# A change to a kernel

A Trainium2 kernel in Tile. Each change is traced through the code before it is run; then its result is given, and at the end why.

## The inputs

The reference program's inputs, by name, type and shape:

~~~text
x: float32 [128, 64, 256]
adj: float32 [64, 64]
L0_gnn_Wg0: float32 [256, 256]
L0_gnn_bg0: float32 [256]
L0_gnn_Wg1: float32 [256, 256]
L0_gnn_bg1: float32 [256]
L0_gnn_Wih: float32 [4, 1024, 256]
L0_gnn_Whh: float32 [4, 1024, 256]
L0_gnn_bih: float32 [4, 1024]
L0_gnn_bhh: float32 [4, 1024]
L1_gnn_W1: float32 [512, 256]
L1_gnn_b1: float32 [512]
L1_gnn_g1: float32 [512]
L1_gnn_be1: float32 [512]
L1_gnn_W2: float32 [256, 512]
L1_gnn_b2: float32 [256]
L1_gnn_g2: float32 [256]
L1_gnn_be2: float32 [256]
L2_gnn_W_lin: float32 [256, 256]
L2_gnn_W_val: float32 [256, 256]
L2_gnn_a: float32 [4, 64]
L2_gnn_W_out: float32 [256, 256]
L2_gnn_src: int32 [512]
L2_gnn_dst: int32 [512]
L3_gnn_W1: float32 [256, 128]
L3_gnn_b1: float32 [128]
L3_gnn_W2: float32 [128, 256]
L3_gnn_b2: float32 [256]
~~~

## The kernel

This version passes the check below. Parts that the changes do not touch are left out, as marked.

~~~python
from contextlib import ExitStack
import concourse.bass as bass
import concourse.tile as tile
from concourse import mybir
from concourse._compat import with_exitstack
F32 = mybir.dt.float32
I32 = mybir.dt.int32
AF = mybir.ActivationFunctionType
ALU = mybir.AluOpType
AX = mybir.AxisListType
PSUM = bass.MemoryType.PSUM
N = 64
NB = 128
D = 256
P = 128
E = 512
NT = NB * N // P
EPS = 2.0 ** -24
SAFMIN = 2.0 ** -126
BIG = 1.0e4
LEAF = 16
QL_FIRST = 32
QL_CHUNK = 16
QL_ROUNDS = 28
# ... lines 25 to 47 left out
def const_array():
    import numpy as np
    blocks = _const_blocks()
    at, pos = 0, {}
    for k, v in blocks.items():
        pos[k] = (at, v.shape[1])
        at += v.shape[1]
    return np.concatenate(list(blocks.values()), axis=1), pos
CONST_POS = const_array()[1]
CONST_COLS = sum(w for _, w in CONST_POS.values())
def u(ap):
    return ap.bitcast(I32)
class Eigh:
    def __init__(self, tc, keep, tmp, psum, consts, ident, ones):
        self.tc, self.nc = tc, tc.nc
        self.keep, self.tmp, self.psum = keep, tmp, psum
        self.ident, self.ones = ident[:N, :N], ones[:N, :N]
        self.consts = consts
        self.junk = keep.tile([N, N], F32, tag="junk", name="junk")
    def c(self, name):
        at, w = CONST_POS[name]
        return self.consts[:, at : at + w]
    def t(self, tag, w=1, bufs=None):
        return self.tmp.tile([N, w], F32, tag=tag, name=tag, bufs=bufs)
    def ps(self, w=N, rows=N):
        return self.psum.tile([P, 512], F32, tag="eps", name="eps")[:rows, :w]
    def tt(self, o, a, b, op):
        self.nc.vector.tensor_tensor(o, a, b, op)
    def mul(self, o, a, b):
        self.tt(o, a, b, ALU.mult)
    def ts(self, o, a, s1, op0, s2=None, op1=ALU.bypass):
        if s2 is None:
            self.nc.vector.tensor_scalar(o, a, s1, None, op0)
        else:
            self.nc.vector.tensor_scalar(o, a, s1, s2, op0, op1)
    def stt(self, o, a, s, b, op0, op1):
        self.nc.vector.scalar_tensor_tensor(o, a, s, b, op0, op1)
    def dot(self, acc, a, b):
        w = a.free_size()
        self.nc.vector.tensor_tensor_reduce(
            out=self.junk[:, :w], in0=a, in1=b, scale=1.0, scalar=0.0,
            op0=ALU.mult, op1=ALU.add, accum_out=acc,
        )
    def put(self, o, mask, data):
        self.nc.vector.copy_predicated(o, u(mask), data)
    def copy(self, o, a):
        self.nc.vector.tensor_copy(o, a)
    def recip(self, o, a):
        self.nc.vector.reciprocal(o, a)
    def mm(self, o, lhsT, rhs):
        self.nc.tensor.matmul(o, lhsT, rhs, start=True, stop=True)
    def twice_sqrt(self, o, h):
        w = h.free_size()
        s, r = self.t("sq_s", w), self.t("sq_r", w)
        self.nc.scalar.activation(s, h, AF.Sqrt)
        self.recip(r, s)
        if w == 1:
            self.stt(o, h, r, s, ALU.mult, ALU.add)
        else:
            self.mul(r, h, r)
            self.tt(o, r, s, ALU.add)
    def abs(self, o, a):
        self.stt(o, a, -1.0, a, ALU.mult, ALU.max)
    def half_sign(self, o, a):
        self.ts(o, a, 0.0, ALU.is_ge, 0.5, ALU.subtract)
    def rows_of(self, o, col, n):
        dg, ps = self.t("dg", N), self.ps(n)
        self.ts(dg[:, :n], self.c(f"diag{n}"), col, ALU.mult)
        self.mm(ps, self.c(f"same{n}"), dg[:, :n])
        self.copy(o, ps)
    def blocks(self, o, x, n, masks):
        for g in range(N // n):
            self.ts(o[:, g * n : (g + 1) * n], x, masks[:, g : g + 1], ALU.mult)
    def transposed(self, o, x):
        ps = self.ps()
        self.nc.tensor.transpose(ps, x, self.ident)
        self.copy(o, ps)
# ... lines 125 to 165 left out
        last, ps = self.t("x"), self.ps(1)
# ... lines 167 to 173 left out
        self.nc.vector.tensor_reduce(m1, drow, AX.X, ALU.max, apply_absolute_value=True)
# ... lines 175 to 186 left out
        for o, src in ((d16, drow), (e16, e)):
# ... lines 188 to 194 left out
        dr, er = self.t("dr", LEAF), self.t("er", LEAF)
# ... lines 196 to 205 left out
    def ql_first(self, d, e, neg, l):
        L = LEAF
        ad, e2, dd, act = (self.t(k, L) for k in ("ad", "e2", "dd", "act"))
        iota = self.c("iota")[:, :L]
# ... lines 210 to 218 left out
    def ql_step(self, d, e, Z, flip, neg):
        L = LEAF
        iota = self.c("iota")[:, :L]
        T = self.t
# ... lines 223 to 248 left out
        dl, dn, dm, el = (T(k) for k in ("dl", "dn", "dm", "el"))
# ... lines 250 to 316 left out
        a, c, x1, x2, sm, df, rt, r1, r2 = (
            T(k) for k in ("va", "vc", "vx1", "vx2", "vsm", "vdf", "vrt", "vr1", "vr2")
        )
# ... lines 320 to 341 left out
        cc, ct, same, one = (T(k) for k in ("vcc", "vct", "vsame", "vone"))
# ... lines 343 to 387 left out
    def leaf_ql(self, d, e, Z, flip):
        tc, nc = self.tc, self.nc
        neg = self.keep.tile([N, LEAF], F32, tag="neg", name="neg")
        left = self.keep.tile([1, 1], I32, tag="left", name="left")
        def unfinished(at_most):
            l, ps = self.t("l"), self.ps(1, 1)
            self.ql_first(d, e, neg, l)
            self.ts(l, l, 50.0, ALU.is_lt)
            self.mm(ps, self.ones[:, 0:1], l)
            self.nc.vector.tensor_scalar(left, ps, 0.5, float(at_most), ALU.is_gt, ALU.mult)
            return nc.values_load(left[0:1, 0:1], min_val=0, max_val=at_most)
# ... lines 399 to 405 left out
    def merge(self, n, Qbd, dcol, erow, Qout, lam):
        T, nc = self.t, self.nc
        diag, same = self.c(f"diag{n}"), self.c(f"same{n}")
        iota = self.c("iota")[:, :n]
# ... lines 410 to 421 left out
        drow, rank, cmp, eq = T("drow", N)[:, :n], T("rank"), T("cmp", N)[:, :n], T("eq", N)[:, :n]
# ... lines 423 to 432 left out
        ps = self.ps(n)
# ... lines 434 to 436 left out
        QT = T("mQT", N)
        self.transposed(QT, Qbd)
        ps = self.ps(n)
# ... lines 440 to 446 left out
        ps = self.ps(n)
# ... lines 448 to 450 left out
        self.nc.vector.tensor_reduce(m1, ds, AX.X, ALU.max, apply_absolute_value=True)
# ... lines 452 to 517 left out
        dcE, kc, nk = T("dcE", bufs=1), T("kc", bufs=1), T("nk")
# ... lines 519 to 531 left out
        both = T("both", N, bufs=1)[:, :n]
# ... lines 533 to 537 left out
        mid, den, sm, ng = T("mid"), T("den", N)[:, :n], T("smr"), T("ng")
        lo, hw, org = T("lo", bufs=1), T("hw", bufs=1), T("org", bufs=1)
        def below(o, at):
            self.ts(den, dd, at, ALU.subtract)
            self.recip(den, den)
            self.dot(sm, den, zk)
            self.ts(o, sm, rho, ALU.mult, -1.0, ALU.is_lt)
# ... lines 545 to 558 left out
        for _ in range(80):
# ... lines 560 to 569 left out
        DT = T("DT", N)[:, :n]
        self.block_transpose(DT, delta, n)
        num, dn = T("num", N)[:, :n], T("dnm", N)[:, :n]
# ... lines 573 to 607 left out
        S = T("S", N)[:, :n]
# ... lines 609 to 612 left out
        ps = self.ps(n)
        self.mm(ps, bt, S)
        self.copy(Qout, ps)
    def block_transpose(self, o, x, n):
        if n == 32:
            self.nc.vector.transpose(o, x)
        else:
            self.transposed(o, x)
    def run(self, A, U, UT):
        k = self.keep
        QT = k.tile([N, 2, N], F32, tag="QT", name="QT")
        e = k.tile([N, N], F32, tag="e", name="e")
        dcol = k.tile([N, 1], F32, tag="dcol", name="dcol")
        d16 = k.tile([N, LEAF], F32, tag="d16", name="d16")
        e16 = k.tile([N, LEAF], F32, tag="e16", name="e16")
        Z = k.tile([N, LEAF], F32, tag="Z", name="Z")
        flip = k.tile([N, 1], F32, tag="flip", name="flip")
# ... lines 630 to 633 left out
        bd = k.tile([N, N], F32, tag="qbd", name="qbd")
        Q32 = k.tile([N, 32], F32, tag="q32", name="q32")
        Q64 = k.tile([N, 2, N], F32, tag="q64", name="q64")
        lam = k.tile([N, 1], F32, tag="lam", name="lam")
        lam2 = k.tile([N, 1], F32, tag="lam2", name="lam2")
# ... lines 639 to 649 left out
def inv_sqrt(nc, pool, o, h):
    s = pool.tile(list(h.shape), F32, tag="is_s", name="is_s")
    r = pool.tile(list(h.shape), F32, tag="is_r", name="is_r")
    nc.scalar.activation(s, h, AF.Sqrt)
    nc.vector.reciprocal(r, s)
    nc.vector.tensor_tensor(r, r, h, ALU.mult)
    nc.vector.tensor_tensor(r, r, s, ALU.add)
    nc.vector.reciprocal(r, r)
    nc.vector.tensor_scalar(o, r, 2.0, None, ALU.mult)
class Norm:
    def __init__(self, nc, pool, X, n):
        self.nc, self.pool, self.X, self.n = nc, pool, X, n
        self.todo = []
    def add(self, t, src):
        nc = self.nc
        if not self.todo:
            self.mv = self.pool.tile([P, self.n, 2], F32, tag="ln_mv", name="ln_mv")
        st = self.pool.tile([P, 6], F32, tag="ln_st", name="ln_st")
        nc.vector.tensor_tensor(self.X[:, t, :], src, self.X[:, t, :], ALU.add)
        nc.vector.bn_stats(st, self.X[:, t, :])
        nc.vector.bn_aggr(self.mv[:, len(self.todo), :], st)
        self.todo.append(t)
        if len(self.todo) == self.n:
            self.flush()
    def flush(self):
        nc, n = self.nc, len(self.todo)
        v = self.pool.tile([P, self.n], F32, tag="ln_v", name="ln_v")
        rs = self.pool.tile([P, self.n], F32, tag="ln_rs", name="ln_rs")
        nc.vector.tensor_scalar(v[:, :n], self.mv[:, :n, 1], 1e-5, None, ALU.add)
        inv_sqrt(nc, self.pool, rs[:, :n], v[:, :n])
        for k, t in enumerate(self.todo):
            x = self.X[:, t, :]
            nc.vector.tensor_scalar(x, x, self.mv[:, k, 0:1], rs[:, k : k + 1], ALU.subtract, ALU.mult)
        self.todo = []
@with_exitstack
def tile_adj_resnorm(ctx: ExitStack, tc: tile.TileContext, I: dict, out: bass.AP, layers: int = 4):
    nc = tc.nc
    v, s, te = nc.vector, nc.scalar, nc.tensor
    const = ctx.enter_context(tc.tile_pool(name="const", bufs=1))
    def load(name, shape, src, eng=nc.sync, dtype=F32):
        t = const.tile(shape, dtype, tag=name, name=name)
        eng.dma_start(t, src)
        return t
    ident = load("ident", [P, P], I["ident"])
    cst = load("cst", [N, CONST_COLS], I["consts"])
    bda = const.tile([P, P], F32, tag="bda", name="bda")
    v.memset(bda, 0.0)
    for b in range(2):
        nc.sync.dma_start(bda[b * N : (b + 1) * N, b * N : (b + 1) * N], I["adjT"])
    X = const.tile([P, NT, D], F32, tag="X", name="X")
    xt = I["x"].rearrange("(t b) n d -> (b n) t d", b=2)
    for g in range(8):
        (nc.sync if g % 2 else nc.gpsimd).dma_start(X[:, 8 * g : 8 * g + 8, :], xt[:, 8 * g : 8 * g + 8, :])
    adj = load("adj", [N, N], I["adj"], s)
    kio = lambda w: w.rearrange("(k p) f -> p k f", p=P)
    wg0 = load("wg0", [P, 2, D], kio(I["Wg0"]), s)
    wg1 = load("wg1", [P, 2, D], kio(I["Wg1"]), s)
    bg0 = load("bg0", [1, D], I["bg0"], s)
    bg1 = load("bg1", [1, D], I["bg1"], s)
    ones = const.tile([P, P], F32, tag="ones", name="ones")
    v.memset(ones, 1.0)
    bdah = const.tile([P, P], F32, tag="bdah", name="bdah")
    bdu = const.tile([P, P], F32, tag="bdu", name="bdu")
    bdut = const.tile([P, P], F32, tag="bdut", name="bdut")
    rsrow = const.tile([1, 4, P], F32, tag="rsrow", name="rsrow")
    with tc.tile_pool(name="ek", bufs=1) as ek, tc.tile_pool(name="et", bufs=2) as et, tc.tile_pool(
        name="eps", bufs=6, space=PSUM
    ) as eps:
        def col(tag):
            return ek.tile([P, 1], F32, tag=tag, name=tag)
        def psum(rows, w):
            return eps.tile([P, 512], F32, tag="eps", name="eps")[:rows, :w]
        cs_, deg, dg, jk = col("cs_"), col("deg"), col("dg"), ek.tile([P, P], F32, tag="jk", name="jk")
        v.tensor_reduce(cs_, bda, AX.X, ALU.add)
        ps = psum(P, 1)
        te.matmul(ps, bda, ones[:, 0:1], start=True, stop=True)
        v.tensor_tensor(deg, ps, cs_, ALU.add)
        v.tensor_tensor(jk, bda, ident, ALU.mult)
        v.tensor_reduce(dg, jk, AX.X, ALU.add)
        v.tensor_tensor(deg, deg, dg, ALU.subtract)
        ps = psum(1, P)
        te.matmul(ps, ones[:, 0:1], bda, start=True, stop=True)
        for k in range(4):
            v.tensor_copy(rsrow[:, k, :], ps)
        deg1, dinv, dv = col("deg1"), col("dinv"), ek.tile([P, P], F32, tag="dv_", name="dv_")
        v.tensor_scalar(deg1, deg, 1.0, None, ALU.add)
        inv_sqrt(nc, et, dinv, deg1)
        v.tensor_scalar(dv, ident, dinv, None, ALU.mult)
        ps = psum(P, P)
        te.matmul(ps, ones, dv, start=True, stop=True)
        v.tensor_tensor(jk, bda, ident, ALU.add)
        v.scalar_tensor_tensor(bdah, jk, dinv, ps, ALU.mult, ALU.mult)
        dpos, A = col("dpos"), ek.tile([N, N], F32, tag="A", name="A")
        v.tensor_scalar(dpos, deg, 0.0, None, ALU.is_gt)
        v.tensor_scalar(deg1, deg, 1e-30, None, ALU.max)
        inv_sqrt(nc, et, dinv, deg1)
        v.tensor_tensor(dinv, dinv, dpos, ALU.mult)
        v.tensor_scalar(dv, ident, dinv, None, ALU.mult)
        dr = psum(N, N)
        te.matmul(dr, ones[:N, :N], dv[:N, :N], start=True, stop=True)
        ps = psum(N, N)
        te.transpose(ps, adj, ident[:N, :N])
        v.tensor_tensor(A, adj, ps, ALU.add)
        v.tensor_scalar(jk[:N, :N], ident[:N, :N], deg[:N], None, ALU.mult)
        v.scalar_tensor_tensor(A, A, -0.5, jk[:N, :N], ALU.mult, ALU.add)
        v.scalar_tensor_tensor(A, A, dinv[:N], dr, ALU.mult, ALU.mult)
        U = ek.tile([P, N], F32, tag="U", name="U")
        UT = ek.tile([P, N], F32, tag="UT", name="UT")
        if layers > 3:
            Eigh(tc, ek, et, eps, cst, ident, ones).run(A, U, UT)
            for bd, m in ((bdu, U), (bdut, UT)):
                v.memset(bd, 0.0)
                for b in range(2):
                    r = slice(b * N, (b + 1) * N)
                    v.tensor_copy(bd[r, r], m[r, :])
    with tc.tile_pool(name="lw", bufs=1) as lw, tc.tile_pool(name="l0", bufs=1) as l0, tc.tile_pool(
        name="l0s", bufs=2
    ) as sm, tc.tile_pool(name="l0p", bufs=8, space=PSUM) as pp:
        G = 4 * D
        wih = lw.tile([P, 4, 2, G], F32, tag="wih", name="wih")
        whh = lw.tile([P, 3, 2, G], F32, tag="whh", name="whh")
        for p in range(4):
            nc.sync.dma_start(wih[:, p], kio(I["WihT"][p]))
            if p:
                nc.gpsimd.dma_start(whh[:, p - 1], kio(I["WhhT"][p]))
        bl = lw.tile([P, 4, 8], F32, tag="bl", name="bl")
        bh = lw.tile([P, 4, 8], F32, tag="bh", name="bh")
# ... lines 777 to 779 left out
        TG, BG = 8, 16
        W = TG * P
        ln = Norm(nc, sm, X, TG)
        for g in range(NT // TG):
            axT = l0.tile([P, 2, W], F32, tag="ay", name="axT")
            for k in range(2):
                for q in range(2):
                    ps = pp.tile([P, 512], F32, tag="ps", name="ps")
                    for j in range(4):
                        te.matmul(ps[:, j * P : (j + 1) * P], X[:, g * TG + q * 4 + j, k * P : (k + 1) * P],
                                  bda, start=True, stop=True)
                    v.tensor_copy(axT[:, k, q * 512 : (q + 1) * 512], ps)
            h1 = l0.tile([P, 2, W], F32, tag="h1", name="h1")
            for c in range(2):
                for q in range(2):
                    ps = pp.tile([P, 512], F32, tag="ps", name="ps")
                    for k in range(2):
                        te.matmul(ps, wg0[:, k, c * P : (c + 1) * P], axT[:, k, q * 512 : (q + 1) * 512],
                                  start=(k == 0), stop=False)
                    te.matmul(ps, bg0[:, c * P : (c + 1) * P], rsrow.rearrange("o a b -> o (a b)"),
                              start=False, stop=True)
                    s.activation(h1[:, c, q * 512 : (q + 1) * 512], ps, AF.Relu)
            y2 = l0.tile([P, TG, D], F32, tag="ay", name="y2")
            for j in range(TG):
                ps = pp.tile([P, 512], F32, tag="ps", name="ps")[:, :D]
# ... lines 805 to 808 left out
            H = l0.tile([P, 2, W], F32, tag="H", name="H", bufs=2)
            for c in range(2):
                for q in range(2):
                    ps = pp.tile([P, 512], F32, tag="ps", name="ps")
# ... lines 813 to 817 left out
            for p in range(1, 5):
                nw = N // p
                nb = 8 if p == 1 else BG
                for b0 in range(0, BG, nb):
                    M = nb * nw
                    def at(c, k):
                        return Hb[:, c, b0 : b0 + nb, k : k + (nw - 1) * p + 1 : p]
                    cst_ = l0.tile([P, 2, 512], F32, tag="lc", name="lc", bufs=2)
                    hst = None
                    for k in range(p):
                        gates = {}
                        for gt in (0, 1, 3, 2):
                            if gt == 1 and k == 0:
                                continue
                            gates[gt] = l0.tile([P, 2, 512], F32, tag="gate", name="gate", bufs=6)
                            for c in range(2):
                                o = gt * 2 + c
                                ps = pp.tile([P, 512], F32, tag="ps", name="ps")[:, :M]
# ... lines 836 to 853 left out
                        if k < p - 1:
                            hst = l0.tile([P, 2, 512], F32, tag="lh", name="lh", bufs=2)
                            v.tensor_tensor(hst[:, :, :M], go, gg, ALU.mult)
                        else:
                            for c in range(2):
                                bw = lambda a: a[:, c, :].rearrange("p (b w) -> p b w", b=nb)
                                v.tensor_tensor(at(c, k), bw(go), bw(gg), ALU.mult)
            for j in range(TG):
                ps = pp.tile([P, 512], F32, tag="ps", name="ps")[:, :D]
                for c in range(2):
                    te.transpose(ps[:, c * P : (c + 1) * P], H[:, c, j * P : (j + 1) * P], ident)
                ln.add(g * TG + j, ps)
    def finish():
        nc.sync.dma_start(out.rearrange("(t b) n d -> (b n) t d", b=2), X)
    if layers == 1:
        return finish()
    with tc.tile_pool(name="l1w", bufs=1) as lw, tc.tile_pool(name="l1s", bufs=2) as sm, tc.tile_pool(
        name="l1p", bufs=6, space=PSUM
    ) as pp:
        def lload(name, shape, src, eng=nc.sync):
            t = lw.tile(shape, F32, tag=name, name=name)
            eng.dma_start(t, src)
            return t
        w1 = lload("w1", [P, 2, 512], kio(I["W1T"]))
        w2 = lload("w2", [P, 4, D], kio(I["W2T"]))
        vec1 = lload("vec1", [P, 3, 4], I["vec1"], s)
        vec2 = lload("vec2", [P, 3, 2], I["vec2"], s)
        NQ = NT // 4
        AT = lw.tile([P, 2, NT * P], F32, tag="AT", name="AT")
        st1 = lw.tile([P, 4, NQ, 6], F32, tag="st1", name="st1")
        st2 = lw.tile([P, 2, NQ, 6], F32, tag="st2", name="st2")
        def first(c, q):
            ps = pp.tile([P, 512], F32, tag="ps", name="ps")
            for k in range(2):
                te.matmul(ps, w1[:, k, c * P : (c + 1) * P], AT[:, k, q * 512 : (q + 1) * 512],
                          start=(k == 0), stop=(k == 1))
            return ps
        def affine(tag, st, vec, n):
            mv = sm.tile([P, n, 2], F32, tag=tag + "mv", name=tag + "mv")
            for c in range(n):
                v.bn_aggr(mv[:, c, :], st[:, c].rearrange("p q k -> p (q k)"))
            sc = lw.tile([P, n], F32, tag=tag + "sc", name=tag + "sc")
            sh = lw.tile([P, n], F32, tag=tag + "sh", name=tag + "sh")
            t = sm.tile([P, n], F32, tag=tag + "t", name=tag + "t")
            v.tensor_scalar(t, mv[:, :, 1], 1e-5, None, ALU.add)
            inv_sqrt(nc, sm, sc, t)
            v.tensor_tensor(sc, sc, vec[:, 1, :], ALU.mult)
            v.tensor_tensor(t, mv[:, :, 0], vec[:, 0, :], ALU.add)
            v.tensor_tensor(t, vec[:, 0, :], t, ALU.subtract)
            v.tensor_tensor(t, t, sc, ALU.mult)
            v.tensor_tensor(sh, t, vec[:, 2, :], ALU.add)
            return sc, sh
        for q in range(NQ):
            for k in range(2):
                ps = pp.tile([P, 512], F32, tag="ps", name="ps")
                for j in range(4):
                    te.matmul(ps[:, j * P : (j + 1) * P], X[:, q * 4 + j, k * P : (k + 1) * P], bdah,
                              start=True, stop=True)
                s.copy(AT[:, k, q * 512 : (q + 1) * 512], ps)
            for c in range(4):
                v.bn_stats(st1[:, c, q, :], first(c, q))
        sc1, sh1 = affine("n1", st1, vec1, 4)
        for q in range(NQ):
            h = sm.tile([P, 4, 512], F32, tag="h", name="h")
            for c in range(4):
                s.activation(h[:, c, :], first(c, q), AF.Relu, bias=sh1[:, c : c + 1], scale=sc1[:, c : c + 1])
            for c in range(2):
                ps = pp.tile([P, 512], F32, tag="ps", name="ps")
# ... lines 922 to 925 left out
        sc2, sh2 = affine("n2", st2, vec2, 2)
        ln = Norm(nc, sm, X, 8)
        for q in range(NQ):
            y = sm.tile([P, 2, 512], F32, tag="y", name="y")
            for c in range(2):
                s.activation(y[:, c, :], AT[:, c, q * 512 : (q + 1) * 512], AF.Identity,
                             bias=sh2[:, c : c + 1], scale=sc2[:, c : c + 1])
            for j in range(4):
                ps = pp.tile([P, 512], F32, tag="ps", name="ps")[:, :D]
                for c in range(2):
                    te.transpose(ps[:, c * P : (c + 1) * P], y[:, c, j * P : (j + 1) * P], ident)
                ln.add(q * 4 + j, ps)
    if layers == 2:
        return finish()
    with tc.tile_pool(name="l2w", bufs=1) as lw, tc.tile_pool(name="l2s", bufs=2) as sm, tc.tile_pool(
        name="l2p", bufs=2, space=PSUM
    ) as pp:
        pmod = lw.tile([P, 1], F32, tag="pmod", name="pmod")
        s.dma_start(pmod, I["pmod"])
        heads = lw.tile([P, P], F32, tag="heads", name="heads")
        s.dma_start(heads, I["heads"])
        acol = lw.tile([P, 2], F32, tag="acol", name="acol")
        s.dma_start(acol, I["acol"])
        wqv = lw.tile([P, 2, 2 * D], F32, tag="wqv", name="wqv")
        nc.sync.dma_start(wqv, kio(I["WqvT"]))
        wo = lw.tile([P, 2, D], F32, tag="wo", name="wo")
        nc.sync.dma_start(wo, kio(I["WoT"]))
        ei = lw.tile([P, 2, E], I32, tag="ei", name="ei")
        for k, name in enumerate(("src", "dst")):
            nc.gpsimd.dma_start(ei[:, k, :], I[name].partition_broadcast(P))
        ef = lw.tile([P, 2, E], F32, tag="ef", name="ef")
        v.tensor_copy(ef, ei)
        OS = lw.tile([P, E], F32, tag="OS", name="OS")
        OD = lw.tile([P, E], F32, tag="OD", name="OD")
        v.tensor_scalar(OS, ef[:, 0, :], pmod, None, ALU.is_equal)
        v.tensor_scalar(OD, ef[:, 1, :], pmod, None, ALU.is_equal)
        GG = lw.tile([P, E], F32, tag="GG", name="GG")
        v.tensor_tensor(GG, OS, OD, ALU.add)
        de = lw.tile([P, 4], I32, tag="de", name="de")
        nc.gpsimd.dma_start(de, I["dcols"])
        def_ = lw.tile([P, 4], F32, tag="def", name="def")
        v.tensor_copy(def_, de)
        iot = lw.tile([P, N], F32, tag="iot", name="iot")
        nc.gpsimd.dma_start(iot, I["iota"])
        ED = lw.tile([P, 4, N], F32, tag="ED", name="ED")
        for k in range(4):
            v.tensor_scalar(ED[:, k, :], iot, def_[:, k : k + 1], None, ALU.is_equal)
        ps = pp.tile([P, 512], F32, tag="s", name="s", bufs=1)
        te.matmul(ps[:N, :], adj, OS[:N, :], start=True, stop=True)
        pick = lw.tile([N, E], F32, tag="pick", name="pick")
        v.tensor_tensor(pick, ps[:N, :], OD[:N, :], ALU.mult)
        ps = pp.tile([P, 512], F32, tag="s", name="s", bufs=1)
        te.matmul(ps, ones[:N, :], pick, start=True, stop=True)
        mk = lw.tile([P, E], F32, tag="mk", name="mk")
        lg = lw.tile([P, E], F32, tag="lg", name="lg")
        v.tensor_scalar(mk, ps, 1e-8, None, ALU.add)
        s.activation(lg, mk, AF.Ln)
        v.tensor_tensor(lg, lg, OS, ALU.mult)
        v.tensor_scalar(mk, OS, 1.0, 1e30, ALU.subtract, ALU.mult)
        v.tensor_tensor(mk, mk, lg, ALU.add)
        ab = lw.tile([P, 2, P], F32, tag="ab", name="ab")
        for c in range(2):
            v.tensor_scalar(ab[:, c, :], heads, acol[:, c : c + 1], None, ALU.mult)
        ln = Norm(nc, sm, X, 4)
        for t in range(NT):
            ps = pp.tile([P, 512], F32, tag="m", name="m", bufs=3)
            for c in range(2):
                te.transpose(ps[:, c * P : (c + 1) * P], X[:, t, c * P : (c + 1) * P], ident)
            xT = sm.tile([P, 2, P], F32, tag="xT", name="xT")
            v.tensor_copy(xT.rearrange("p c n -> p (c n)"), ps[:, :D])
            ps = pp.tile([P, 512], F32, tag="m", name="m", bufs=3)
            for c in range(2):
                te.matmul(ps, xT[:, c, :], wqv[:, c, :], start=(c == 0), stop=(c == 1))
            xqv = sm.tile([P, 512], F32, tag="xqv", name="xqv")
            s.copy(xqv, ps)
            yT = sm.tile([P, 2, P], F32, tag="yT", name="yT")
            for b in range(2):
                r = slice(b * N, (b + 1) * N)
                pm = pp.tile([P, 512], F32, tag="m", name="m", bufs=3)
                for c in range(2):
                    pl = pp.tile([P, 512], F32, tag="l", name="l", bufs=2)
                    te.matmul(pl, xqv[r, c * P : (c + 1) * P], GG[r, :], start=True, stop=True)
                    xs = sm.tile([P, E], F32, tag="xs", name="xs", bufs=3)
                    s.copy(xs, pl)
                    v.scalar_tensor_tensor(xs, pl, 0.2, xs, ALU.mult, ALU.max)
                    pss = pp.tile([P, 512], F32, tag="s", name="s", bufs=1)
                    te.matmul(pss, ab[:, c, :], xs, start=True, stop=True)
                    sc = sm.tile([P, E], F32, tag="sc", name="sc", bufs=3)
                    mx, dn = (sm.tile([P, 1], F32, tag=k, name=k, bufs=4) for k in ("mx", "dn"))
                    v.tensor_tensor_reduce(out=sc, in0=pss, in1=mk, scale=1.0, scalar=-3e38,
                                           op0=ALU.add, op1=ALU.max, accum_out=mx)
                    v.tensor_scalar(mx, mx, -1e29, -1.0, ALU.max, ALU.mult)
                    s.activation(sc, sc, AF.Exp, bias=mx, accum_out=dn)
                    v.tensor_scalar(dn, dn, 1e-30, None, ALU.max)
                    v.reciprocal(dn, dn)
                    dr = sm.tile([P, P], F32, tag="dr", name="dr", bufs=3)
                    v.tensor_scalar(dr, ident, dn, None, ALU.mult)
                    pt = pp.tile([P, 512], F32, tag="t", name="t", bufs=2)
                    for k in range(4):
                        te.matmul(pt[:, k * P : (k + 1) * P], sc[:, k * P : (k + 1) * P], dr, start=True, stop=True)
                    at = sm.tile([P, 512], F32, tag="at", name="at", bufs=3)
                    (v.tensor_copy if c else s.copy)(at, pt)
                    for k in range(4):
                        te.matmul(pm[r, c * P : (c + 1) * P], ED[:, k, :], at[:, k * P : (k + 1) * P],
                                  start=(k == 0), stop=(k == 3))
                mt = sm.tile([P, D], F32, tag="mt", name="mt")
                v.tensor_copy(mt[r, :], pm[r, :D])
                py = pp.tile([P, 512], F32, tag="m", name="m", bufs=3)
                for h in range(4):
                    te.matmul(py[(h % 2) * N : (h % 2 + 1) * N, (h // 2) * N : (h // 2 + 1) * N],
                              xqv[r, D + h * N : D + (h + 1) * N], mt[r, h * N : (h + 1) * N], start=True, stop=True)
                v.tensor_copy(yT[:, :, r], py[:, :P].rearrange("p (c n) -> p c n", c=2))
            po = pp.tile([P, 512], F32, tag="m", name="m", bufs=3)[:, :D]
            for c in range(2):
                te.matmul(po, yT[:, c, :], wo[:, c, :], start=(c == 0), stop=(c == 1))
            ln.add(t, po)
    if layers == 3:
        return finish()
    with tc.tile_pool(name="l3w", bufs=1) as lw, tc.tile_pool(name="l3s", bufs=2) as sm, tc.tile_pool(
        name="l3p", bufs=8, space=PSUM
    ) as pp:
        w1 = lw.tile([P, 2, P], F32, tag="w31", name="w31")
        nc.sync.dma_start(w1, kio(I["W31"]))
        w2 = lw.tile([P, D], F32, tag="w32", name="w32")
        nc.sync.dma_start(w2, I["W32"])
        b1 = lw.tile([P, 1], F32, tag="b31", name="b31")
        s.dma_start(b1, I["b31"])
        b2 = lw.tile([1, D], F32, tag="b32", name="b32")
        s.dma_start(b2, I["b32"])
        ln = Norm(nc, sm, X, 4)
        ov = out.rearrange("(t b) n d -> (b n) t d", b=2)
        for q in range(NT // 4):
            ag = sm.tile([P, 2, 512], F32, tag="ag", name="ag")
            for k in range(2):
                ps = pp.tile([P, 512], F32, tag="ps", name="ps")
                for j in range(4):
                    te.matmul(ps[:, j * P : (j + 1) * P], X[:, q * 4 + j, k * P : (k + 1) * P], bdu,
                              start=True, stop=True)
                v.tensor_copy(ag[:, k, :], ps)
            ps = pp.tile([P, 512], F32, tag="ps", name="ps")
            for k in range(2):
                te.matmul(ps, w1[:, k, :], ag[:, k, :], start=(k == 0), stop=(k == 1))
            h = sm.tile([P, 512], F32, tag="h3", name="h3")
            s.activation(h, ps, AF.Relu, bias=b1)
            for j in range(4):
                ps = pp.tile([P, 512], F32, tag="ps", name="ps")[:, :D]
                te.matmul(ps, h[:, j * P : (j + 1) * P], w2, start=True, stop=False)
                te.matmul(ps, ones[0:1, :], b2, start=False, stop=True)
                y = sm.tile([P, D], F32, tag="y3", name="y3")
                s.copy(y, ps)
                ps = pp.tile([P, 512], F32, tag="ps", name="ps")[:, :D]
                te.matmul(ps, bdut, y, start=True, stop=True)
                ln.add(q * 4 + j, ps)
            nc.sync.dma_start(ov[:, q * 4 : q * 4 + 4, :], X[:, q * 4 : q * 4 + 4, :])
def host_arrays(i):
    import numpy as np
    L0, L1, L2, L3 = ("L0_gnn_", "L1_gnn_", "L2_gnn_", "L3_gnn_")
    i = {k: np.asarray(a) for k, a in i.items()}
    cols = lambda a: a.reshape(-1, P).T
    swap = lambda a: a.transpose(0, 2, 1)
    pp = np.arange(P)
    a = {
        "x": i["x"],
        "adj": i["adj"],
        "adjT": i["adj"].T,
        "Wg0": i[L0 + "Wg0"],
        "Wg1": i[L0 + "Wg1"],
# ... lines 1093 to 1101 left out
        "vec2": np.stack([cols(i[L1 + k]) for k in ("b2", "g2", "be2")], 1),
        "WqvT": np.concatenate([i[L2 + "W_lin"].T, i[L2 + "W_val"].T], 1),
        "WoT": i[L2 + "W_out"].T,
        "acol": cols(i[L2 + "a"]),
        "src": i[L2 + "src"],
        "dst": i[L2 + "dst"],
        "dcols": cols(i[L2 + "dst"]),
        "W31": i[L3 + "W1"],
        "W32": i[L3 + "W2"],
        "b31": i[L3 + "b1"][:, None],
        "b32": i[L3 + "b2"][None],
        "consts": const_array()[0],
        "ident": np.eye(P, dtype=np.float32),
        "pmod": (pp % N).astype(np.float32)[:, None],
        "iota": np.broadcast_to(np.arange(N, dtype=np.float32), (P, N)),
        "heads": (pp[:, None] // N == pp[None, :] // N).astype(np.float32),
    }
    return {k: np.ascontiguousarray(x) for k, x in a.items()}
def kernel(**inputs):
    import concourse.bacc as _bacc
    from concourse.bass_utils import run_bass_kernel_spmd as _run
    nc = _bacc.Bacc("TRN2", target_bir_lowering=False, num_devices=1)
    arrays = {f"in_{k}_dram": a for k, a in host_arrays(inputs).items()}
    aps = {
        k[3:-5]: nc.dram_tensor(k, a.shape, mybir.dt.from_np(a.dtype), kind="ExternalInput").ap()
        for k, a in arrays.items()
    }
    out = nc.dram_tensor("out_0_dram", (NB, N, D), F32, kind="ExternalOutput").ap()
# ... lines 1130 to 1134 left out
~~~

## The check

Each version is built for the chip and then run in the instruction-level simulator with its race detector on. The run must end, and the outputs must be finite and agree with the reference within bounds. A version can fail by a data race, a semaphore race, a deadlock, NaN or inf, wrong values, a read of memory that it has not written, or a refusal by the build. The simulator fills memory that was never written with NaN and refuses most reads of bytes that still belong to an earlier tile. Tile gives a tile its slot at its first write; tiles of one tag take their slots in the order in which the code first writes them, while other ready work may be reordered; a deadlock over slots is found when the kernel is built.

## Change 1, to the kernel above

~~~diff
--- before.py
+++ after.py
@@ -708,6 +708,81 @@
     bg1 = load("bg1", [1, D], I["bg1"], s)
     ones = const.tile([P, P], F32, tag="ones", name="ones")
     v.memset(ones, 1.0)
+    EDGE = (("GG", E), ("lg", E), ("kp", E + 1), ("br", E + 1), ("ES", 4 * N), ("ED", 4 * N))
+    WE = sum(w for _, w in EDGE)
+    dram = ctx.enter_context(tc.tile_pool(name="dram", bufs=1, space=bass.MemoryType.DRAM))
+    edge_d = dram.tile([P, WE], F32, tag="edge_d", name="edge_d")
+    def edge_tables(t):
+        at, o = 0, {}
+        for name, w in EDGE:
+            o[name] = t[:, at : at + w]
+            at += w
+        return [o[k] for k in ("GG", "lg", "kp", "br")] + [o[k].rearrange("p (k n) -> p k n", n=N) for k in ("ES", "ED")]
+    with tc.tile_pool(name="gk", bufs=1) as gk, tc.tile_pool(name="gp", bufs=2, space=PSUM) as gp:
+        def gt_(tag, shape, dtype=F32, bufs=None):
+            return gk.tile(shape, dtype, tag=tag, name=tag, bufs=bufs)
+        edge_s = gt_("edge_s", [P, WE])
+        GG, lg, kp, br, ES, ED = edge_tables(edge_s)
+        pmod = gt_("pmod", [P, 1])
+        s.dma_start(pmod, I["pmod"])
+        iot = gt_("iot", [P, N])
+        nc.gpsimd.dma_start(iot, I["iota"])
+        ei, ef = gt_("ei", [P, 2, E], I32), gt_("ef", [P, 2, E])
+        for k, name in enumerate(("src", "dst")):
+            nc.gpsimd.dma_start(ei[:, k, :], I[name].partition_broadcast(P))
+        v.tensor_copy(ef, ei)
+        ec, ecf = gt_("ec", [P, 2, 4], I32), gt_("ecf", [P, 2, 4])
+        for k, name in enumerate(("src", "dst")):
+            nc.gpsimd.dma_start(ec[:, k, :], I[name].rearrange("(k p) -> p k", p=P))
+        v.tensor_copy(ecf, ec)
+        it, itf = gt_("it", [P, E], I32), gt_("itf", [P, E])
+        nc.gpsimd.iota(it, pattern=[[1, E]], base=0, channel_multiplier=0)
+        v.tensor_copy(itf, it)
+        ic, icf = gt_("ic", [P, 4], I32), gt_("icf", [P, 4])
+        nc.gpsimd.iota(ic, pattern=[[P, 4]], base=0, channel_multiplier=1)
+        v.tensor_copy(icf, ic)
+        kr, kc, cmp, rank = gt_("kr", [P, E]), gt_("kc", [P, 4]), gt_("cmp_", [P, E]), gt_("rank_", [P, 4])
+        v.scalar_tensor_tensor(kr, ef[:, 0, :], float(E), itf, ALU.mult, ALU.add)
+        v.scalar_tensor_tensor(kc, ecf[:, 0, :], float(E), icf, ALU.mult, ALU.add)
+        PM = gt_("PM", [P, 4, E])
+        for k in range(4):
+            v.tensor_scalar(cmp, kr, kc[:, k : k + 1], None, ALU.is_lt)
+            v.tensor_reduce(rank[:, k : k + 1], cmp, AX.X, ALU.add)
+            v.tensor_scalar(PM[:, k, :], itf, rank[:, k : k + 1], None, ALU.is_equal)
+        row = [gt_(f"row{w}", [P, E]) for w in range(2)]
+        for w in range(2):
+            ps = gp.tile([P, 512], F32, tag="gp", name="gp")
+            for k in range(4):
+                lb = gt_("lb", [P, P], bufs=2)
+                v.tensor_scalar(lb, ones, ecf[:, w, k : k + 1], None, ALU.mult)
+                te.matmul(ps, lb, PM[:, k, :], start=(k == 0), stop=(k == 3))
+            v.tensor_copy(row[w], ps)
+        sc_ = gt_("sc_", [P, 4, 2])
+        ps = gp.tile([P, 512], F32, tag="gp", name="gp")
+        for j in range(4):
+            for k in range(4):
+                te.matmul(ps[:, 2 * j : 2 * j + 2], PM[:, k, j * P : (j + 1) * P], ecf[:, :, k],
+                          start=(k == 0), stop=(k == 3))
+        v.tensor_copy(sc_.rearrange("p k w -> p (k w)"), ps[:, :8])
+        for k in range(4):
+            for w, o in enumerate((ES, ED)):
+                v.tensor_scalar(o[:, k, :], iot, sc_[:, k, w : w + 1], None, ALU.is_equal)
+        v.memset(kp, 0.0)
+        v.tensor_tensor(kp[:, 1:E], row[0][:, 1:], row[0][:, : E - 1], ALU.is_equal)
+        v.tensor_scalar(br, kp, 1.0, 1e30, ALU.subtract, ALU.mult)
+        OS, OD = gt_("OS", [P, E]), gt_("OD", [P, E])
+        v.tensor_scalar(OS, row[0], pmod, None, ALU.is_equal)
+        v.tensor_scalar(OD, row[1], pmod, None, ALU.is_equal)
+        v.tensor_tensor(GG, OS, OD, ALU.add)
+        ps = gp.tile([P, 512], F32, tag="gp", name="gp")
+        te.matmul(ps[:N, :], adj, OS[:N, :], start=True, stop=True)
+        pick = gt_("pick", [N, E])
+        v.tensor_tensor(pick, ps[:N, :], OD[:N, :], ALU.mult)
+        ps = gp.tile([P, 512], F32, tag="gp", name="gp")
+        te.matmul(ps, ones[:N, :], pick, start=True, stop=True)
+        v.tensor_scalar(cmp, ps, 1e-8, None, ALU.add)
+        s.activation(lg, cmp, AF.Ln)
+        nc.sync.dma_start(edge_d, edge_s)
     bdah = const.tile([P, P], F32, tag="bdah", name="bdah")
     bdu = const.tile([P, P], F32, tag="bdu", name="bdu")
     bdut = const.tile([P, P], F32, tag="bdut", name="bdut")
@@ -937,108 +1012,143 @@
                 ln.add(q * 4 + j, ps)
     if layers == 2:
         return finish()
+    HB = NB // 2
+    HT = NT // 2
     with tc.tile_pool(name="l2w", bufs=1) as lw, tc.tile_pool(name="l2s", bufs=2) as sm, tc.tile_pool(
-        name="l2p", bufs=2, space=PSUM
-    ) as pp:
-        pmod = lw.tile([P, 1], F32, tag="pmod", name="pmod")
-        s.dma_start(pmod, I["pmod"])
+        name="l2p", bufs=3, space=PSUM
+    ) as pp, tc.tile_pool(name="l2g", bufs=3, space=PSUM) as pg, tc.tile_pool(name="l2c", bufs=2, space=PSUM) as pc:
+        edge_s = lw.tile([P, WE], F32, tag="edge_s", name="edge_s")
+        nc.sync.dma_start(edge_s, edge_d)
+        GG, lg, kp, br, ES, ED = edge_tables(edge_s)
         heads = lw.tile([P, P], F32, tag="heads", name="heads")
         s.dma_start(heads, I["heads"])
         acol = lw.tile([P, 2], F32, tag="acol", name="acol")
         s.dma_start(acol, I["acol"])
-        wqv = lw.tile([P, 2, 2 * D], F32, tag="wqv", name="wqv")
-        nc.sync.dma_start(wqv, kio(I["WqvT"]))
+        wq = lw.tile([P, 2, D + 4], F32, tag="wq", name="wq")
+        wv = lw.tile([P, 2, D], F32, tag="wv", name="wv")
+        nc.sync.dma_start(wq[:, :, :D], kio(I["WqvT"])[:, :, :D])
+        nc.sync.dma_start(wv, kio(I["WqvT"])[:, :, D:])
         wo = lw.tile([P, 2, D], F32, tag="wo", name="wo")
         nc.sync.dma_start(wo, kio(I["WoT"]))
-        ei = lw.tile([P, 2, E], I32, tag="ei", name="ei")
-        for k, name in enumerate(("src", "dst")):
-            nc.gpsimd.dma_start(ei[:, k, :], I[name].partition_broadcast(P))
-        ef = lw.tile([P, 2, E], F32, tag="ef", name="ef")
-        v.tensor_copy(ef, ei)
-        OS = lw.tile([P, E], F32, tag="OS", name="OS")
-        OD = lw.tile([P, E], F32, tag="OD", name="OD")
-        v.tensor_scalar(OS, ef[:, 0, :], pmod, None, ALU.is_equal)
-        v.tensor_scalar(OD, ef[:, 1, :], pmod, None, ALU.is_equal)
-        GG = lw.tile([P, E], F32, tag="GG", name="GG")
-        v.tensor_tensor(GG, OS, OD, ALU.add)
-        de = lw.tile([P, 4], I32, tag="de", name="de")
-        nc.gpsimd.dma_start(de, I["dcols"])
-        def_ = lw.tile([P, 4], F32, tag="def", name="def")
-        v.tensor_copy(def_, de)
-        iot = lw.tile([P, N], F32, tag="iot", name="iot")
-        nc.gpsimd.dma_start(iot, I["iota"])
-        ED = lw.tile([P, 4, N], F32, tag="ED", name="ED")
-        for k in range(4):
-            v.tensor_scalar(ED[:, k, :], iot, def_[:, k : k + 1], None, ALU.is_equal)
-        ps = pp.tile([P, 512], F32, tag="s", name="s", bufs=1)
-        te.matmul(ps[:N, :], adj, OS[:N, :], start=True, stop=True)
-        pick = lw.tile([N, E], F32, tag="pick", name="pick")
-        v.tensor_tensor(pick, ps[:N, :], OD[:N, :], ALU.mult)
-        ps = pp.tile([P, 512], F32, tag="s", name="s", bufs=1)
-        te.matmul(ps, ones[:N, :], pick, start=True, stop=True)
-        mk = lw.tile([P, E], F32, tag="mk", name="mk")
-        lg = lw.tile([P, E], F32, tag="lg", name="lg")
-        v.tensor_scalar(mk, ps, 1e-8, None, ALU.add)
-        s.activation(lg, mk, AF.Ln)
-        v.tensor_tensor(lg, lg, OS, ALU.mult)
-        v.tensor_scalar(mk, OS, 1.0, 1e30, ALU.subtract, ALU.mult)
-        v.tensor_tensor(mk, mk, lg, ALU.add)
-        ab = lw.tile([P, 2, P], F32, tag="ab", name="ab")
+        ah = lw.tile([P, 2, 2], F32, tag="ah", name="ah")
         for c in range(2):
-            v.tensor_scalar(ab[:, c, :], heads, acol[:, c : c + 1], None, ALU.mult)
+            for h in range(2):
+                v.tensor_scalar(ah[:, c, h : h + 1], heads[:, h * N : h * N + 1], acol[:, c : c + 1], 0.2,
+                                ALU.mult, ALU.mult)
+        ps = pp.tile([P, 512], F32, tag="m", name="m")
+        for k in range(2):
+            for c in range(2):
+                te.transpose(ps[:, (k * 2 + c) * P : (k * 2 + c + 1) * P], wq[:, k, c * P : (c + 1) * P], ident)
+        wqt = lw.tile([P, 512], F32, tag="wqt", name="wqt")
+        v.tensor_copy(wqt, ps)
+        ps = pp.tile([P, 512], F32, tag="m", name="m")
+        for k in range(2):
+            for c in range(2):
+                te.matmul(ps[:, k * 4 + c * 2 : k * 4 + c * 2 + 2], wqt[:, (k * 2 + c) * P : (k * 2 + c + 1) * P],
+                          ah[:, c, :], start=True, stop=True)
+        for k in range(2):
+            v.tensor_copy(wq[:, k, D:], ps[:, k * 4 : k * 4 + 4])
+        az = lw.tile([P, 2, 3 * N], F32, tag="az", name="az")
+        v.memset(az, 0.0)
+        for c in range(2):
+            for h in range(2):
+                v.tensor_scalar(az[:, c, (h + 1) * N - 1 : (h + 1) * N], ah[:, c, h : h + 1], 4.0, None, ALU.mult)
+        QB = [lw.tile([P, 2, 2, HB], F32, tag=f"QB{k}", name=f"QB{k}") for k in range(2)]
+        for q in QB:
+            v.memset(q, 0.0)
+        M2 = lw.tile([P, 4, HT, N], F32, tag="M2", name="M2")
         ln = Norm(nc, sm, X, 4)
-        for t in range(NT):
-            ps = pp.tile([P, 512], F32, tag="m", name="m", bufs=3)
+        kf, kb, bf, bb = kp[:, :E], kp[:, 1:], br[:, :E], br[:, 1:]
+        def scores(half):
+            xv = []
+            sc = [pc.tile([P, 512], F32, tag="sc", name="sc") for _ in range(2)]
+            for tt in range(HT):
+                t = half * HT + tt
+                ps = pp.tile([P, 512], F32, tag="m", name="m")
+                for c in range(2):
+                    te.transpose(ps[:, c * P : (c + 1) * P], X[:, t, c * P : (c + 1) * P], ident)
+                xT = sm.tile([P, 2, P], F32, tag="xT", name="xT")
+                v.tensor_copy(xT.rearrange("p c n -> p (c n)"), ps[:, :D])
+                pq = pp.tile([P, 512], F32, tag="m", name="m")[:, : D + 4]
+                pv = pp.tile([P, 512], F32, tag="m", name="m")[:, :D]
+                for c in range(2):
+                    te.matmul(pq, xT[:, c, :], wq[:, c, :], start=(c == 0), stop=(c == 1))
+                    te.matmul(pv, xT[:, c, :], wv[:, c, :], start=(c == 0), stop=(c == 1))
+                xq = sm.tile([P, D + 4], F32, tag="xq", name="xq", bufs=3)
+                s.copy(xq, pq)
+                xv.append(sm.tile([P, D], F32, tag="xv", name="xv", bufs=HT + 8))
+                v.tensor_copy(xv[-1], pv)
+                for b in range(2):
+                    r = slice(b * N, (b + 1) * N)
+                    v.tensor_copy(QB[half][r, :, :, 2 * tt + b], xq[r, D:].rearrange("p (c h) -> p c h", c=2))
+                for c in range(2):
+                    pl = [pg.tile([P, 512], F32, tag="l", name="l") for _ in range(2)]
+                    for b in range(2):
+                        r = slice(b * N, (b + 1) * N)
+                        te.matmul(pl[b], xq[r, c * P : (c + 1) * P], GG[r, :], start=True, stop=True)
+                    for b in range(2):
+                        hb = 2 * tt + b
+                        xs = sm.tile([P, E], F32, tag="xs", name="xs", bufs=4)
+                        if b == 0 or tt % 4:
+                            s.activation(xs, pl[b], AF.Relu)
+                        else:
+                            v.tensor_scalar(xs, pl[b], 0.0, None, ALU.max)
+                        te.matmul(sc[c], az[:, c, N - 1 - hb : 3 * N - 1 - hb], xs, start=(hb == 0), stop=False)
             for c in range(2):
-                te.transpose(ps[:, c * P : (c + 1) * P], X[:, t, c * P : (c + 1) * P], ident)
-            xT = sm.tile([P, 2, P], F32, tag="xT", name="xT")
-            v.tensor_copy(xT.rearrange("p c n -> p (c n)"), ps[:, :D])
-            ps = pp.tile([P, 512], F32, tag="m", name="m", bufs=3)
+                te.matmul(sc[c], QB[half][:, c].rearrange("p h b -> p (h b)"), GG, start=False, stop=True)
+            return sc, xv
+        def softmax(sc):
+            at = sm.tile([P, 4, 2, 2, HB], F32, tag="at", name="at", bufs=1)
             for c in range(2):
-                te.matmul(ps, xT[:, c, :], wqv[:, c, :], start=(c == 0), stop=(c == 1))
-            xqv = sm.tile([P, 512], F32, tag="xqv", name="xqv")
-            s.copy(xqv, ps)
-            yT = sm.tile([P, 2, P], F32, tag="yT", name="yT")
-            for b in range(2):
-                r = slice(b * N, (b + 1) * N)
-                pm = pp.tile([P, 512], F32, tag="m", name="m", bufs=3)
-                for c in range(2):
-                    pl = pp.tile([P, 512], F32, tag="l", name="l", bufs=2)
-                    te.matmul(pl, xqv[r, c * P : (c + 1) * P], GG[r, :], start=True, stop=True)
-                    xs = sm.tile([P, E], F32, tag="xs", name="xs", bufs=3)
-                    s.copy(xs, pl)
-                    v.scalar_tensor_tensor(xs, pl, 0.2, xs, ALU.mult, ALU.max)
-                    pss = pp.tile([P, 512], F32, tag="s", name="s", bufs=1)
-                    te.matmul(pss, ab[:, c, :], xs, start=True, stop=True)
-                    sc = sm.tile([P, E], F32, tag="sc", name="sc", bufs=3)
-                    mx, dn = (sm.tile([P, 1], F32, tag=k, name=k, bufs=4) for k in ("mx", "dn"))
-                    v.tensor_tensor_reduce(out=sc, in0=pss, in1=mk, scale=1.0, scalar=-3e38,
-                                           op0=ALU.add, op1=ALU.max, accum_out=mx)
-                    v.tensor_scalar(mx, mx, -1e29, -1.0, ALU.max, ALU.mult)
-                    s.activation(sc, sc, AF.Exp, bias=mx, accum_out=dn)
-                    v.tensor_scalar(dn, dn, 1e-30, None, ALU.max)
-                    v.reciprocal(dn, dn)
-                    dr = sm.tile([P, P], F32, tag="dr", name="dr", bufs=3)
-                    v.tensor_scalar(dr, ident, dn, None, ALU.mult)
-                    pt = pp.tile([P, 512], F32, tag="t", name="t", bufs=2)
+                e = sm.tile([P, E], F32, tag="se", name="se")
+                f = sm.tile([P, E], F32, tag="sf", name="sf")
+                v.tensor_tensor(e, sc[c], lg, ALU.add)
+                v.tensor_tensor_scan(f, bf, e, -1e30, ALU.add, ALU.max)
+                v.tensor_tensor_scan(f[:, ::-1], bb[:, ::-1], f[:, ::-1], -1e30, ALU.add, ALU.max)
+                v.tensor_tensor(e, e, f, ALU.subtract)
+                s.activation(e, e, AF.Exp)
+                v.tensor_tensor_scan(f, kf, e, 0.0, ALU.mult, ALU.add)
+                v.tensor_tensor_scan(f[:, ::-1], kb[:, ::-1], f[:, ::-1], 0.0, ALU.mult, ALU.max)
+                v.reciprocal(f, f)
+                v.tensor_tensor(e, e, f, ALU.mult)
+                ps = pg.tile([P, 512], F32, tag="l", name="l")
+                for k in range(4):
+                    te.transpose(ps[:, k * P : (k + 1) * P], e[:, k * P : (k + 1) * P], ident)
+                s.copy(at[:, :, c], ps.rearrange("p (k h b) -> p k h b", k=4, h=2))
+            return at
+        def weights(at):
+            av = at.rearrange("p k c h (t b) -> p k (c h) t b", b=2)
+            for s0 in range(0, N, 4):
+                ps = pg.tile([P, 512], F32, tag="l", name="l")
+                for i in range(4):
+                    so = sm.tile([P, 4, N], F32, tag="so", name="so", bufs=4)
+                    nc.gpsimd.tensor_tensor(so, ED, ES[:, :, s0 + i : s0 + i + 1].to_broadcast([P, 4, N]), ALU.mult)
                     for k in range(4):
-                        te.matmul(pt[:, k * P : (k + 1) * P], sc[:, k * P : (k + 1) * P], dr, start=True, stop=True)
-                    at = sm.tile([P, 512], F32, tag="at", name="at", bufs=3)
-                    (v.tensor_copy if c else s.copy)(at, pt)
-                    for k in range(4):
-                        te.matmul(pm[r, c * P : (c + 1) * P], ED[:, k, :], at[:, k * P : (k + 1) * P],
-                                  start=(k == 0), stop=(k == 3))
-                mt = sm.tile([P, D], F32, tag="mt", name="mt")
-                v.tensor_copy(mt[r, :], pm[r, :D])
-                py = pp.tile([P, 512], F32, tag="m", name="m", bufs=3)
-                for h in range(4):
-                    te.matmul(py[(h % 2) * N : (h % 2 + 1) * N, (h // 2) * N : (h // 2 + 1) * N],
-                              xqv[r, D + h * N : D + (h + 1) * N], mt[r, h * N : (h + 1) * N], start=True, stop=True)
-                v.tensor_copy(yT[:, :, r], py[:, :P].rearrange("p (c n) -> p c n", c=2))
-            po = pp.tile([P, 512], F32, tag="m", name="m", bufs=3)[:, :D]
-            for c in range(2):
-                te.matmul(po, yT[:, c, :], wo[:, c, :], start=(c == 0), stop=(c == 1))
-            ln.add(t, po)
+                        for b in range(2):
+                            te.matmul(ps[b * N : (b + 1) * N, i * P : (i + 1) * P], so[:, k, :], av[:, k, :, :, b],
+                                      start=(k == 0), stop=(k == 3))
+                v.tensor_copy(M2[:, :, :, s0 : s0 + 4], ps.rearrange("p (i h t) -> p h t i", i=4, h=4))
+        def values(half, xv):
+            for t0 in range(0, HT, 2):
+                yT = sm.tile([P, 2, 2, P], F32, tag="yT", name="yT")
+                for b in range(2):
+                    r = slice(b * N, (b + 1) * N)
+                    py = pp.tile([P, 512], F32, tag="m", name="m")
+                    for i in range(2):
+                        for h in range(4):
+                            o = i * P + (h // 2) * N
+                            te.matmul(py[(h % 2) * N : (h % 2 + 1) * N, o : o + N],
+                                      xv[t0 + i][r, h * N : (h + 1) * N], M2[r, h, t0 + i, :], start=True, stop=True)
+                    (s.copy if b else v.tensor_copy)(yT[:, :, :, r], py[:, :D].rearrange("p (i c n) -> p i c n", i=2, c=2))
+                for i in range(2):
+                    po = pp.tile([P, 512], F32, tag="m", name="m")[:, :D]
+                    for c in range(2):
+                        te.matmul(po, yT[:, i, c, :], wo[:, c, :], start=(c == 0), stop=(c == 1))
+                    ln.add(half * HT + t0 + i, po)
+        for half in range(2):
+            sc, xv = scores(half)
+            weights(softmax(sc))
+            values(half, xv)
     if layers == 3:
         return finish()
     with tc.tile_pool(name="l3w", bufs=1) as lw, tc.tile_pool(name="l3s", bufs=2) as sm, tc.tile_pool(
~~~

### Trace

1. Hunks.
- Hunk 1 adds a prologue: DRAM tile `edge_d` [128, WE], SBUF pool `gk` (bufs=1), PSUM pool `gp` (2 banks). It sorts the edges, builds GG, lg, kp, br, ES and ED in `edge_s`, and stores them to DRAM.
- Hunk 2 rewrites layer 2: PSUM pools `pp` (tag m, 3), `pg` (tag l, 3) and `pc` (tag sc, 2); new tiles `wq`, `wv`, `ah`, `wqt`, `az`, `QB`, `M2`, `xv` (bufs 40); functions `scores`, `softmax`, `weights`, `values` run per half.

2. SBUF space per partition in layer 2.
- const: X is 64·256·4 = 65536 B. `ident`, `bda`, `ones`, `bdah`, `bdu`, `bdut` take 3072, `adj` 256, `wg0`/`wg1` 4096, `bg0`/`bg1` 2048, `rsrow` 2048. That is 77056 plus `cst`, whose width is left out.
- lw: WE = 512+512+513+513+256+256 = 2562, so `edge_s` is 10248 B. `heads` 512, `wq` 2080, `wv` 2048, `wo` 2048, `wqt` 2048, `az` 1536, `QB` 2048, `M2` 4·32·64·4 = 32768. About 55.4 KB.
- sm: `xT` 2048, `xq` 3120, `xv` 40960, `xs` 8192, `at` 4096, `se` 4096, `sf` 4096, `so` 4096, `yT` 4096, Norm under 1 KB. About 75.5 KB.
- The sum is about 208,000 B against about 212,800 B, which is within 5 KiB, so the bytes are redone with 32-byte rounding. lw: 10272+512+32+2080+2048+2048+32+2048+1536+2048+32768 = 55424. sm: 2048+3168+40960+8192+4096·5 = 74848, plus Norm's six tags × 2 × 32 = 384, giving 75232. Total 77056+55424+75232 = 207,712 B.
- `at` needs a recount: [P,4,2,2,64] is 1024 floats, 4096 B with bufs=1, which stands.
- About 5,100 B remain for `cst`, or about 1,275 columns. `_const_blocks` is left out, so this cannot be closed by count. Layer 0 of the passing code holds 56 KiB of weights and l0 tags of 8+8+16+8+24+8 = 72 KiB, 128 KiB in all (131,072 B plus small tiles), against 130,656 B here. The new layer is therefore no larger than one that already fits beside the same const pool.
- PSUM: 3+3+2 = 8 banks, which fits. The prologue pool, about 45 KB, is released before the later pools open.

3. Prologue DMAs. `I[name].rearrange("(k p) -> p k", p=P)` gives 512 single-element descriptors per DMA, with a last-dim step of 128. The Trainium skill, "DMA: Bandwidth & Descriptors", calls a strided last dim one descriptor per element: slow, and far below the descriptor limit. Whether the builder accepts it silently is not shown. The passing code used a host-transposed `dcols` instead, so a refusal stays an open risk.

4. The sort.
- The key is src·512 + edge index, below 32768 and exact in fp32. `ic` = p + 128k matches `ec[p,k]` = edge k·128+p.
- rank counts smaller keys, so `PM[:,k,:]` is a permutation. `row[w]` holds the sorted src or dst on every partition.
- The `sc_` groups j = 0..3 run one after another in one bank on disjoint columns. Each `start` clears bits only after the earlier group has finished, and data stays. Columns 0..7 are all written before `ps[:, :8]` is read.
- `v.memset(kp, 0.0)` covers columns 0 and 512. `br` is 0 inside a segment and -1e30 at a break. All six tables are written before `dma_start(edge_d, edge_s)`, and Tile tracks the DRAM tile through to the reload.

5. Scores.
- leaky(x) = 0.2x + 0.8·relu(x). `ah` = 0.2·a masked per head, and `az` = 4·ah = 0.8·a, at columns 63 and 127.
- The window starts at 63−hb and is 128 wide. Head 0 lands on row hb, head 1 on row 64+hb. For hb=0 it spans columns 63..190 and for hb=63 columns 0..127, both inside 192.
- The linear part is `wq[:, k, D:]` = Wq·ah, written before the first `pq` matmul. `QB[r, c, h, 2tt+b]` is nonzero only on the partitions of batch b, by the memset. GG repeats mod 64, so contracting over 128 partitions gives row h·64+hb, matching the relu part.
- `sc[0]` and `sc[1]` are separate banks, each opened at `hb == 0` and closed by the QB matmul. `pq` and `pv` are separate tiles, so their interleaved groups do not share bits. The two row tiles b=0,1 write `pl[0]` and `pl[1]`, which are different banks.

6. Slots.
- m: `ps` is released after the `xT` copy; `pq` and `pv` take the other two slots.
- l: two live per c, out of 3.
- `xv`: 32 live through `values`. In half 1, tiles 32..39 take the free slots, and tile 40 waits on `values(0)`, which needs m slots. Could `scores(1)` hold all three? m tiles are first written in code order, so every `py` and `po` of `values(0)` gets its slot before any m tile of `scores(1)`. No cycle forms.
- sc of half 1 waits only on `softmax(0)`.

7. Softmax.
- The forward scan computes max(br+state, e) and resets at breaks. The backward scan uses `bb[i]` = br[i+1], which resets at segment ends, so `f` becomes the segment max.
- The in-place reversed scan reads and writes the same element in the same order.
- The sum scan kf·state + e, followed by the backward max of prefix sums, gives the segment total. It is at least 1, so the reciprocal is finite.
- This is a softmax over edges sharing src, as the old mask `OS` gave per node. `at[p,k,c,h,b]` matches `(k h b)`. `e` has one PSUM input only.

8. Weights.
- `so[e,k,d]` = ED·ES[s], in SBUF on GpSimd, which is legal.
- The b=0 and b=1 groups interleave in one bank but write partitions 0–63 and 64–127. The Trainium skill, "PSUM — Partial Sum Buffer", makes the zero region bank × written quadrants, so b=1's `start` leaves the bits of b=0 set. They are column tiles of one row tile, so no collision arises.
- The moving operand `av[:, k, :, :, b]` is (c h)=4 × t=32 = 128 columns, giving M2[(b,d), head, t, s]. Sixteen trips fill s = 0..63 before `values` reads it. The half 1 rewrite is ordered by Tile's tracking.

9. Values. `py` is allocated inside the `b` loop, so each row tile has its own bank. Output partitions are (h%2)·64 + feature and columns i·128 + (h//2)·64 + s; all 256 columns are written on all 128 partitions. `(i c n)` maps them to `yT[:, i, c, r]`, the old layout. X[t] is updated by `ln.add` after its read in `scores`, and 32 adds per half flush evenly in fours.

10. Weighing. No certain fault was found. The possible ones are build refusals: the strided `ec` DMA, the reversed scan operands, and SBUF room that depends on the unseen `cst`. The riskiest new access is the interleaved accumulation in `weights`, closed by `ps[b * N : (b + 1) * N, i * P : (i + 1) * P]`, which keeps the groups in separate quadrants. A pass is expected, with a refusal by the build as the main alternative.

Verdict before the run: it passes the check (chance of passing: 62 in 100).

### Result

The version passed the check. It also gave the right result on a Trainium2 chip.

## Why change 1 passed

A near version failed with a data race:

~~~text
PsumBankConflict: PSUM bank conflict (core 0): PE WRITE(m_21151) and the earlier PE WRITE(m_21151) both use PSUM bank 1, partitions 0-31, and nothing orders them: the earlier instruction is PE instruction #4673 and engine PE is only synchronized with PE instructions through #4670. PSUM collision: two Tensor Engine matmuls from different row tiles (stationary operands at SBUF partitions 0 and 64, tiling mode 64x64) write the same PSUM bank quadrant (partitions 0-63 and 0-63) without ordering. The PE array runs different row tiles of one tiling mode concurrently; on trn2 this is NRT error 1004 (PSUM_COLLISION) at 4 or more fp32 columns per matmul and silently wrong sums at 1-2 columns.
[cut]
~~~

From that version to this one:

~~~diff
--- before.py
+++ after.py
@@ -1130,18 +1130,20 @@
                 v.tensor_copy(M2[:, :, :, s0 : s0 + 4], ps.rearrange("p (i h t) -> p h t i", i=4, h=4))
         def values(half, xv):
-            for tt in range(HT):
-                py = pp.tile([P, 512], F32, tag="m", name="m")
+            for t0 in range(0, HT, 2):
+                yT = sm.tile([P, 2, 2, P], F32, tag="yT", name="yT")
                 for b in range(2):
                     r = slice(b * N, (b + 1) * N)
-                    for h in range(4):
-                        o = (h // 2) * P + b * N
-                        te.matmul(py[(h % 2) * N : (h % 2 + 1) * N, o : o + N],
-                                  xv[tt][r, h * N : (h + 1) * N], M2[r, h, tt, :], start=True, stop=True)
-                yT = sm.tile([P, 2, P], F32, tag="yT", name="yT")
-                s.copy(yT.rearrange("p c n -> p (c n)"), py[:, :D])
-                po = pp.tile([P, 512], F32, tag="m", name="m")[:, :D]
-                for c in range(2):
-                    te.matmul(po, yT[:, c, :], wo[:, c, :], start=(c == 0), stop=(c == 1))
-                ln.add(half * HT + tt, po)
+                    py = pp.tile([P, 512], F32, tag="m", name="m")
+                    for i in range(2):
+                        for h in range(4):
+                            o = i * P + (h // 2) * N
+                            te.matmul(py[(h % 2) * N : (h % 2 + 1) * N, o : o + N],
+                                      xv[t0 + i][r, h * N : (h + 1) * N], M2[r, h, t0 + i, :], start=True, stop=True)
+                    (s.copy if b else v.tensor_copy)(yT[:, :, :, r], py[:, :D].rearrange("p (i c n) -> p i c n", i=2, c=2))
+                for i in range(2):
+                    po = pp.tile([P, 512], F32, tag="m", name="m")[:, :D]
+                    for c in range(2):
+                        te.matmul(po, yT[:, i, c, :], wo[:, c, :], start=(c == 0), stop=(c == 1))
+                    ln.add(half * HT + t0 + i, po)
         for half in range(2):
             sc, xv = scores(half)
~~~

The most fragile place was the value matmuls in `values`. Their operands `xv[t0 + i][r, ...]` and `M2[r, h, t0 + i, :]` start at SBUF partition 0 for b=0 and 64 for b=1, so the two batches are different row tiles of the array. The deciding rule is in the Trainium skill, "PSUM — Partial Sum Buffer": different row tiles may not write one bank at once, and software must keep them apart. The message says the same.

The near version allocated one `py` per `tt`, outside `for b in range(2):`. Both row tiles then wrote partitions `(h % 2) * N` onward of that tile, kept apart only by columns through `o = (h // 2) * P + b * N`. The message names tile `m_21151`, stationary operands at partitions 0 and 64, tiling 64x64 and output partitions 0-63 twice, which likely is an even-head matmul of b=0 against one of b=1. Disjoint columns gave no protection.

This version puts `py = pp.tile([P, 512], F32, tag="m", name="m")` inside the `b` loop, so each row tile writes its own live tile and bank, and its 256 used columns come from two values of `i` instead. The original kernel was protected the same way, with `py` allocated per `b`. The chip run also gave the right result.

The trace in hindsight. Step 9 decided it: `py` is allocated inside the `b` loop. Step 10 named `weights` as riskiest, while the near version broke in `values`.

The counts of step 2 hold on a recount: Norm's six tags give 384 B, and the tags `ay` 8, `h1` 8, `H` 16, `lc` 8, `gate` 24 and `lh` 8 give 72 KiB.

Step 2's count left the unseen `cst` width open. The result settles SBUF room, the strided `ec` DMA and the reversed scans.

To carry over. When matmuls of one tiling mode whose operands start at different SBUF partitions (0 and 64) are packed into the same PSUM partitions with nothing ordering them, check that each row tile gets its own PSUM tile; separate columns of one bank do not keep them apart.
